# A change to a kernel

A Trainium2 kernel in Tile for eight cores. Each change is traced through the code before it is run; then its result is given, and at the end why.

## The inputs

From the reference program:

~~~python
kernel_name = 'mk_adaln_d1_jaxref_r4_11f3d8'
~~~

The reference program's inputs, by name, type and shape, before any split over the cores:

~~~text
L0_attn_hidden_states: bfloat16 [4, 1024, 512]
L0_attn_q_w: bfloat16 [512, 512]
L0_attn_q_b: bfloat16 [512]
L0_attn_k_w: bfloat16 [32, 512]
L0_attn_k_b: bfloat16 [32]
L0_attn_v_w: bfloat16 [32, 512]
L0_attn_v_b: bfloat16 [32]
L0_attn_o_w: bfloat16 [512, 512]
L0_attn_o_b: bfloat16 [512]
L0_ffn_SU_ug: bfloat16 [512]
L0_ffn_SU_dp: bfloat16 [2048]
L0_ffn_Wscale_ug: bfloat16 [4096]
L0_ffn_Wscale_dp: bfloat16 [512]
L0_ffn_W_up: bfloat16 [2048, 512]
L0_ffn_W_gate: bfloat16 [2048, 512]
L0_ffn_W_down: bfloat16 [512, 2048]
L0_c: bfloat16 [4, 512]
L0_wmod: bfloat16 [512, 3072]
~~~

## The kernel

This version passes the check below.

~~~python
import math
from contextlib import ExitStack
import ml_dtypes
import numpy as np
import concourse.bass as bass
from concourse import mybir
BF = mybir.dt.bfloat16
F32 = mybir.dt.float32
AF = mybir.ActivationFunctionType
OP = mybir.AluOpType
AX = mybir.AxisListType
def input_shard_spec():
    ab = ("core_a", "core_b")
    abh = ("core_a", "core_b", "hbm")
    return {
        "L0_attn_hidden_states": (ab, None, None),
        "L0_wmod": (None, abh),
        "L0_ffn_W_up": (abh, None),
        "L0_ffn_W_gate": (abh, None),
        "L0_ffn_W_down": (abh, None),
    }
def _had(n):
    h = np.array([[1.0]])
    while h.shape[0] < n:
        h = np.block([[h, h], [h, -h]])
    return h
def _consts():
    ident = np.eye(128)
    h128 = _had(128)
    a4 = np.zeros((128, 128))
    h4 = _had(4)
    for i in range(32):
        for c in range(4):
            for c2 in range(4):
                a4[i * 4 + c, c2 * 32 + i] = h4[c, c2]
    a16 = np.zeros((128, 128))
    h16 = _had(16)
    for d in range(8):
        for c in range(16):
            for c2 in range(16):
                a16[d * 16 + c, c2 * 8 + d] = h16[c, c2]
    k = np.arange(128)
    tri = (k[:, None] <= k[None, :]).astype(np.float64)
    return np.concatenate([ident, h128, a4, a16, tri], axis=1).astype(ml_dtypes.bfloat16)
def _flags():
    f = np.zeros((2, 128, 4))
    for p in range(2):
        for s in range(4):
            f[p, :, s] = 1.0 if (s % 2 == 1) == (p == 0) else 0.0
    return f.astype(ml_dtypes.bfloat16)
OWN = ([0, 3, 4, 7], [1, 2, 5, 6])
def kernel(tc, ins, outs):
    nc = tc.nc
    x_in = ins["L0_attn_hidden_states"]
    out = outs[0]
    pid = nc.partition_id()
    par = pid % 2
    cst_d = nc.inline_tensor(_consts(), name="cst_tab")
    flg_d = nc.inline_tensor(_flags(), name="flg_tab")
    with (
        ExitStack() as stack,
        tc.sbuf_pool(name="w", bufs=1) as P,
        tc.sbuf_pool(name="work", bufs=2) as W,
        tc.psum_pool(name="pS", bufs=2) as PS,
        tc.psum_pool(name="pA", bufs=1) as PA,
        tc.psum_pool(name="pM", bufs=3) as PM,
    ):
        def mm(name, dtype=F32, shape=None):
            return PM.tile(shape or [128, 512], dtype, name=name, tag="mm")
        cst = P.tile([128, 640], BF, name="cst")
        ident = cst[:, 0:128]
        h128 = cst[:, 128:256]
        a4 = cst[:, 256:384]
        a16 = cst[:, 384:512]
        tri = cst[:, 512:640]
        crow = P.tile([4, 512], BF, name="crow")
        wm = P.tile([128, 4, 384], BF, name="wm")
        xo = P.tile([128, 4, 512], BF, name="xo")
        xt = P.tile([128, 4, 512], BF, name="xt")
        kvw = P.tile([64, 512], BF, name="kvw")
        qw = P.tile([128, 4, 512], BF, name="qw", tag="t4")
        NR = 65
        rows = P.tile([NR, 128], BF, name="rows")
        vbr = P.tile([1, 32], BF, name="vbr")
        flg = P.tile([128, 4], BF, name="flg")
        raw = P.tile([128, 3, 8, 128], BF, name="raw", tag="t6")
        ow = P.tile([128, 4, 512], BF, name="ow")
        modx = P.tile([128, 8, 8], F32, name="modx")
        wug = [P.tile([128, 8, 2, 4, 128], BF, name=f"wug{h}") for h in range(2)]
        wdn = P.tile([128, 8, 16, 64], BF, name="wdn")
        gat = [P.tile([128, 8, 512], BF, name=f"gat{s}") for s in range(4)]
        cc = stack.enter_context(tc.collective(
            replica_groups=[list(range(8))],
            shared_outs=[modx[:], wug[0][:], wug[1][:], wdn[:]] + [g[:] for g in gat], sems=8))
        stack.enter_context(tc.manual_schedule(engines={
            mybir.EngineType.PE, mybir.EngineType.Activation, mybir.EngineType.DVE,
            mybir.EngineType.Pool, mybir.EngineType.SP}))
        ones = P.tile([128, 128], BF, name="ones")
        nc.vector.memset(ones[:], 1.0)
        warm = P.tile([128, 8], F32, name="warm")
        nc.scalar.activation(warm[:], ones[:, 0:8], AF.Tanh)
        mine_mod = P.tile([128, 8, 8], F32, name="mine_mod")
        nc.vector.memset(mine_mod[:], 0.0)
        vx = P.tile([128, 8, 33], BF, name="vx")
        vm = P.tile([128, 4, 33], BF, name="vm")
        nc.vector.memset(vx[:, :, 32:33], 1.0)
        mhalf = P.tile([128, 4], F32, name="mhalf")
        nc.vector.memset(mhalf[:], -0.5)
        own_t = [par, 3 - par, par + 4, 7 - par]
        oth_t = [1 - par, par + 2, 5 - par, par + 6]
        nc.sync.dma_start(out=crow[:], in_=ins["L0_c"][:, :])
        nc.sync.dma_start(out=cst[:], in_=cst_d[:, :])
        nc.sync.dma_start(out=wm[:], in_=ins["L0_wmod"].rearrange("(k p) n -> p k n", p=128))
        for s in range(4):
            nc.sync.dma_start(out=xo[:, s, :], in_=x_in[0, bass.ds(own_t[s] * 128, 128), :])
        nc.sync.dma_start(out=kvw[0:32, :], in_=ins["L0_attn_k_w"][:, :])
        nc.sync.dma_start(out=kvw[32:64, :], in_=ins["L0_attn_v_w"][:, :])
        nc.sync.dma_start(out=qw[:], in_=ins["L0_attn_q_w"].rearrange("(k p) n -> p k n", p=128))
        def raw_src(n):
            return ins[n][:, :].flatten().rearrange("(g q p) -> q g p", q=128, p=128)
        r0 = 0
        for n, k in (("L0_attn_q_b", 4), ("L0_ffn_SU_ug", 4), ("L0_ffn_SU_dp", 16), ("L0_attn_o_b", 4),
                     ("L0_ffn_Wscale_dp", 4), ("L0_ffn_Wscale_ug", 32)):
            q = nc.sync if k == 32 or n == "L0_ffn_SU_dp" else nc.gpsimd
            q.dma_start(out=rows[r0:r0 + k, :], in_=ins[n].rearrange("(c p) -> c p", p=128))
            r0 += k
        kb_row = ins["L0_attn_k_b"].rearrange("(o n) -> o n", o=1)
        nc.gpsimd.dma_start(out=rows[64:65, :].rearrange("o (g n) -> o g n", g=4),
                            in_=kb_row.unsqueeze(1).to_broadcast([1, 4, 32]))
        nc.sync.dma_start(out=vbr[:], in_=ins["L0_attn_v_b"].rearrange("(o n) -> o n", o=1))
        for s in range(4):
            nc.sync.dma_start(out=xt[:, s, :], in_=x_in[0, bass.ds(oth_t[s] * 128, 128), :])
        for h in range(2):
            for i, n in enumerate(("L0_ffn_W_up", "L0_ffn_W_gate")):
                nc.sync.dma_start(out=raw[:, i, 4 * h:4 * h + 4, :], in_=raw_src(n)[:, 4 * h:4 * h + 4, :])
        nc.sync.dma_start(out=raw[:, 2, :, :], in_=raw_src("L0_ffn_W_down"))
        nc.sync.dma_start(out=ow[:], in_=ins["L0_attn_o_w"].rearrange("(k p) n -> p k n", p=128))
        nc.sync.dma_start(out=flg[:], in_=flg_d[bass.ds(par, 1), :, :].rearrange("o p f -> p (o f)"))
        pcT = mm("pcT", BF, [128, 4, 4])
        for k in range(4):
            nc.tensor.transpose(pcT[:, k, :], crow[:, 128 * k:128 * k + 128], ident[0:4, 0:4])
        cth = P.tile([128, 4, 4], F32, name="cth")
        nc.scalar.activation(cth[:], pcT[:], AF.Tanh, scale=0.5)
        csT = P.tile([128, 4, 4, 2], BF, name="csT")
        nc.vector.scalar_tensor_tensor(csT[:], cth[:].unsqueeze(3).to_broadcast([128, 4, 4, 2]), 1.0,
                                       pcT[:].unsqueeze(3).to_broadcast([128, 4, 4, 2]), OP.add, OP.mult)
        pmod = mm("pmod", shape=[128, 3, 8])
        for j in range(3):
            for k in range(4):
                nc.tensor.matmul(pmod[:, j, :], wm[:, k, 128 * j:128 * j + 128], csT[:, k, :, :],
                                 start=(k == 0), stop=(k == 3))
        modc = P.tile([128, 24], F32, name="modc")
        SA, CA, GA, SB, CB, GB = (4 * v for v in range(6))
        class LN:
            def __init__(self, n):
                self.n = n
                self.mv = W.tile([128, 4, 2], F32, name="mv", bufs=3)
                self.rs = W.tile([128, 4], F32, name="rs", bufs=3)
                self.nm = W.tile([128, 4], F32, name="nm", bufs=3)
            def stat(self, i, src):
                st = W.tile([128, 6], F32, name="st", bufs=4)
                nc.vector.bn_stats(st[:], src)
                nc.vector.bn_aggr(self.mv[:, i, :], st[:])
            def root(self, a, b):
                ve = W.tile([128, 4], F32, name="ve", bufs=3)
                nc.vector.tensor_scalar(ve[:, a:b], self.mv[:, a:b, 1], 1e-5, 0.0, OP.add, OP.add)
                nc.gpsimd.tensor_tensor(out=self.rs[:, a:b], in0=ve[:, a:b], in1=mhalf[:, a:b], op=OP.pow)
            def neg(self, a, b):
                nc.vector.scalar_tensor_tensor(self.nm[:, a:b], self.mv[:, a:b, 0], -1.0, self.rs[:, a:b],
                                               OP.mult, OP.mult)
            def act(self, i, dst, src):
                nc.scalar.activation(dst, src, AF.Identity, bias=self.nm[:, i:i + 1], scale=self.rs[:, i:i + 1])
            def dve(self, i, dst, src):
                nc.vector.tensor_scalar(dst, src, self.mv[:, i, 0:1], self.rs[:, i:i + 1], OP.subtract, OP.mult)
        xn = P.tile([128, 8, 512], BF, name="xn", tag="t8a")
        hT = P.tile([128, 4, 1024], BF, name="hT", tag="t8b")
        lo, lt = LN(4), LN(4)
        lo.stat(0, xo[:, 0, :])
        nc.vector.tensor_scalar(mine_mod[:, :, 0:3], pmod[:].rearrange("p j s -> p s j"), 0.5, 0.0, OP.mult, OP.add)
        inc = cc.remote_dma_broadcast_einops(modx[:], mine_mod[:], remote_sem=cc.sems[0],
                                             rearrange="R p S f -> S p R f")
        cc.wait_inc(cc.sems[0], inc, acquire=[modx[:]])
        lo.stat(1, xo[:, 1, :])
        lo.root(0, 2)
        lo.stat(2, xo[:, 2, :])
        lo.stat(3, xo[:, 3, :])
        lo.root(2, 4)
        lo.dve(0, xn[:, 0, :], xo[:, 0, :])
        lo.dve(1, xn[:, 1, :], xo[:, 1, :])
        lo.dve(2, xn[:, 2, :], xo[:, 2, :])
        lo.dve(3, xn[:, 3, :], xo[:, 3, :])
        def heat(n):
            dum = mm("dum")
            for _ in range(n):
                nc.tensor.matmul(dum[:], ones[:], cst[:, 0:512], start=True, stop=True)
        qwT = P.tile([128, 4, 512], BF, name="qwT")
        kwT = P.tile([128, 4, 4, 32], BF, name="kwT")
        vwT = P.tile([128, 4, 32], BF, name="vwT")
        def qw_t(k):
            pt = mm("ptq", BF, [128, 1024])
            for o in range(4):
                nc.tensor.transpose(pt[:, 128 * o:128 * o + 128], qw[:, o, 128 * k:128 * k + 128], ident)
            nc.scalar.copy(qwT[:, k, :], pt[:, 0:512])
        heat(5)
        pk = mm("pk", BF, [128, 1024])
        for k in range(4):
            nc.tensor.transpose(pk[:, 64 * k:64 * k + 64], kvw[:, 128 * k:128 * k + 128], ident[0:64, 0:64])
        pkv = pk[:, 0:256].rearrange("p (k t f) -> p k t f", k=4, t=2)
        nc.scalar.copy(vwT[:], pkv[:, :, 1, :])
        nc.scalar.copy(kwT[:], pkv[:, :, 0, :].unsqueeze(2).to_broadcast([128, 4, 4, 32]))
        heat(3)
        for k in range(4):
            qw_t(k)
        prow = mm("prow", BF, [128, 1024])
        nc.tensor.transpose(prow[:, 0:NR], rows[:], ident[0:NR, 0:NR])
        cols = P.tile([128, NR], F32, name="cols")
        pvb = PA.tile([128, 32], F32, name="pvb", tag="pa")
        nc.tensor.matmul(pvb[:], ones[0:1, :], vbr[:], start=True, stop=True)
        vbb = P.tile([128, 32], F32, name="vbb")
        lt.stat(0, xt[:, 0, :])
        nc.vector.tensor_copy(out=cols[:], in_=prow[:, 0:NR])
        QB, SUG, SDP, OB, WSD, WSU, WSG, KB = 0, 4, 8, 24, 28, 32, 48, 64
        nc.vector.tensor_copy(out=vbb[:], in_=pvb[:])
        mine_dn = P.tile([128, 16, 64], BF, name="mine_dn")
        mine_ug = [P.tile([128, 2, 4, 128], BF, name=f"mine_ug{h}") for h in range(2)]
        def prep_ug(h):
            for i in range(2):
                p1 = mm("p1", shape=[128, 4, 128])
                for g in range(4):
                    nc.tensor.matmul(p1[:, g, :], raw[:, i, 4 * h + g, :], a4, start=True, stop=True)
                s1 = W.tile([128, 4, 4, 32], BF, name="s1")
                s1v, p1v = s1[:].rearrange("p c g i -> p g c i"), p1[:].rearrange("p g (c i) -> p g c i", c=4)
                if h == 0:
                    nc.scalar.copy(s1v, p1v)
                else:
                    nc.vector.tensor_copy(out=s1v, in_=p1v)
                yield
                p2 = mm("p2", shape=[128, 4, 128])
                nc.tensor.matmul(p2[:], h128, s1[:], start=True, stop=True)
                nc.vector.tensor_tensor(out=mine_ug[h][:, i, :, :], in0=p2[:],
                                        in1=sus[:, 0:4].unsqueeze(2).to_broadcast([128, 4, 128]), op=OP.mult)
                yield
            inc = cc.remote_dma_broadcast_einops(
                wug[h][:].rearrange("p r a c n -> p r (a c n)"), mine_ug[h][:].rearrange("p a c n -> p (a c n)"),
                remote_sem=cc.sems[1 + h], repeat="R p f -> S p R f")
            cc.wait_inc(cc.sems[1 + h], inc, acquire=[wug[h][:]])
            yield
        def prep_dn():
            for g4 in range(2):
                p1 = mm("p1", shape=[128, 4, 128])
                for g in range(4):
                    nc.tensor.matmul(p1[:, g, :], raw[:, 2, 4 * g4 + g, :], a16, start=True, stop=True)
                s1d = W.tile([128, 4, 128], BF, name="s1d")
                nc.vector.tensor_copy(out=s1d[:], in_=p1[:])
                yield
                p3 = mm("p3", shape=[128, 4, 16, 8])
                nc.tensor.matmul(p3[:], h128, s1d[:], start=True, stop=True)
                nc.vector.tensor_tensor(
                    out=mine_dn[:].rearrange("p c (g d) -> p g c d", d=8)[:, 4 * g4:4 * g4 + 4, :, :],
                    in0=p3[:],
                    in1=sus[:, 4:20].unsqueeze(1).unsqueeze(3).to_broadcast([128, 4, 16, 8]), op=OP.mult)
                yield
            inc = cc.remote_dma_broadcast_einops(
                wdn[:].rearrange("p r c n -> p r (c n)"), mine_dn[:].rearrange("p c n -> p (c n)"),
                remote_sem=cc.sems[3], repeat="R p f -> S p R f")
            cc.wait_inc(cc.sems[3], inc, acquire=[wdn[:]])
            yield
        qT = P.tile([128, 4, 512], BF, name="qT")
        kT = P.tile([128, 1024], BF, name="kT")
        def xn_t(half):
            pts = [PS.tile([128, 2, 512], BF, name="pth", tag="ps") for _ in range(2)]
            for s in range(4):
                for c in range(4):
                    nc.tensor.transpose(pts[c // 2][:, c % 2, 128 * s:128 * s + 128],
                                        xn[:, 4 * half + s, 128 * c:128 * c + 128], ident)
            return pts
        def h_evac(half, pts, act):
            for ch in range(4):
                dst, src = hT[:, ch, 512 * half:512 * half + 512], pts[ch // 2][:, ch % 2, :]
                if (ch < 2) == act:
                    if act:
                        nc.scalar.activation(dst, src, AF.Identity, bias=modc[:, SA + ch:SA + ch + 1],
                                             scale=modc[:, CA + ch:CA + ch + 1])
                    else:
                        nc.vector.tensor_scalar(dst, src, modc[:, CA + ch:CA + ch + 1],
                                                modc[:, SA + ch:SA + ch + 1], OP.mult, OP.add)
        def k_proj(half):
            pkk = PA.tile([128, 512], F32, name="pkk", tag="pa")
            for k in range(4):
                nc.tensor.matmul(pkk[:], kwT[:, k, :, :], hT[:, k, 512 * half:512 * half + 512],
                                 start=(k == 0), stop=(k == 3))
            yield
            nc.vector.tensor_scalar(kT[:, 512 * half:512 * half + 512], pkk[:], cols[:, KB:KB + 1], 0.0, OP.add, OP.add)
            yield
        def v_proj(half):
            pv = PA.tile([128, 4, 32], F32, name="pv", tag="pa")
            for s in range(4):
                for k in range(4):
                    t0 = 512 * half + 128 * s
                    nc.tensor.matmul(pv[:, s, :], hT[:, k, t0:t0 + 128], vwT[:, k, :], start=(k == 0), stop=(k == 3))
            nc.vector.tensor_tensor(out=vx[:, 4 * half:4 * half + 4, 0:32], in0=pv[:],
                                    in1=vbb[:].unsqueeze(1).to_broadcast([128, 4, 32]), op=OP.add)
        def q_proj(f):
            pq = mm("pq")
            for k in range(4):
                nc.tensor.matmul(pq[:], qwT[:, k, 128 * f:128 * f + 128], hT[:, k, 0:512],
                                 start=(k == 0), stop=(k == 3))
            nc.scalar.activation(qT[:, f, :], pq[:], AF.Identity, bias=cols[:, f:f + 1], scale=1.0)
        gates = P.tile([128, 2, 4], F32, name="gates")
        sgh = P.tile([128, 16], F32, name="sgh")
        wprod = P.tile([128, 16], F32, name="wprod")
        brow = P.tile([128, 2, 4], F32, name="brow")
        pt0 = xn_t(0)
        nc.vector.tensor_copy(out=modc[:].rearrange("p (r j) -> p r j", j=3), in_=modx[:, :, 0:3])
        for v in (CA, CB):
            nc.vector.tensor_scalar(modc[:, v:v + 4], modc[:, v:v + 4], 1.0, 0.0, OP.add, OP.add)
        h_evac(0, pt0, True)
        lt.stat(1, xt[:, 1, :])
        h_evac(0, pt0, False)
        sus = P.tile([128, 20], F32, name="sus")
        nc.vector.tensor_scalar(sus[:, 0:4], cols[:, SUG:SUG + 4], 1.0 / math.sqrt(512.0), 0.0, OP.mult, OP.add)
        nc.vector.tensor_scalar(sus[:, 4:20], cols[:, SDP:SDP + 16], 1.0 / math.sqrt(2048.0), 0.0, OP.mult, OP.add)
        G = nc.gpsimd
        for e, v in enumerate((GA, GB)):
            sg = W.tile([128, 4], F32, name="sg4")
            G.tensor_scalar(sg[:], modc[:, v:v + 4], 0.0, 0.0, OP.is_ge, OP.add)
            mg = W.tile([128, 4], F32, name="mg4")
            G.tensor_scalar(mg[:], modc[:, v:v + 4], 0.25, 0.0, OP.max, OP.add)
            ml = W.tile([128, 4], F32, name="ml4")
            G.tensor_scalar(ml[:], modc[:, v:v + 4], -0.25, 0.0, OP.min, OP.add)
            G.tensor_tensor(out=mg[:], in0=mg[:], in1=ml[:], op=OP.subtract)
            G.tensor_tensor(out=mg[:], in0=mg[:], in1=sg[:], op=OP.mult)
            G.tensor_tensor(out=gates[:, e, :], in0=mg[:], in1=ml[:], op=OP.add)
        G.tensor_tensor(out=brow[:, 0, :], in0=gates[:, 0, :], in1=cols[:, OB:OB + 4], op=OP.mult)
        G.tensor_tensor(out=brow[:, 1, :], in0=gates[:, 1, :], in1=cols[:, WSD:WSD + 4], op=OP.mult)
        gob = P.tile([128, 512], BF, name="gob")
        gb = P.tile([128, 512], F32, name="gb")
        woT = P.tile([128, 4, 512], BF, name="woT", tag="t4")
        xr = P.tile([128, 4, 512], BF, name="xr")
        def row_bcast(e, dst):
            dgs = []
            for o in range(4):
                dg = W.tile([128, 128], BF, name="dg", bufs=4)
                nc.gpsimd.tensor_scalar(dg[:], ident, brow[:, e, o:o + 1], 0.0, OP.mult, OP.add)
                dgs.append(dg)
            yield
            pb = mm("pb")
            for o in range(4):
                nc.tensor.matmul(pb[:, 128 * o:128 * o + 128], ones[:], dgs[o][:], start=True, stop=True)
            nc.vector.tensor_copy(out=dst[:], in_=pb[:])
            yield
        def xr_steps():
            for s in range(4):
                nc.gpsimd.tensor_tensor(out=xr[:, s, :], in0=xo[:, s, :], in1=gob[:], op=OP.add)
                yield
        def wo_steps():
            for o in range(4):
                nc.gpsimd.tensor_scalar(ow[:, o, :], ow[:, o, :], gates[:, 0, o:o + 1], 0.0, OP.mult, OP.add)
            yield
            for k in range(4):
                pt = mm("pto", BF, [128, 1024])
                for o in range(4):
                    nc.tensor.transpose(pt[:, 128 * o:128 * o + 128], ow[:, o, 128 * k:128 * k + 128], ident)
                nc.vector.tensor_copy(out=woT[:, k, :], in_=pt[:, 0:512])
                if k % 2:
                    yield
        ug1, pdn, wo, ro, rb, xrs = prep_ug(1), prep_dn(), wo_steps(), row_bcast(0, gob), row_bcast(1, gb), xr_steps()
        next(ro)
        ug0 = prep_ug(0)
        next(ug0)
        kp = k_proj(0)
        next(kp)
        lt.stat(2, xt[:, 2, :])
        q_proj(0)
        next(kp)
        lt.stat(3, xt[:, 3, :])
        lt.root(0, 4)
        next(ug0)
        q_proj(1)
        next(ug0)
        next(ro)
        lt.neg(0, 4)
        lt.dve(0, xn[:, 4, :], xt[:, 0, :])
        lt.dve(1, xn[:, 5, :], xt[:, 1, :])
        lt.act(2, xn[:, 6, :], xt[:, 2, :])
        lt.dve(3, xn[:, 7, :], xt[:, 3, :])
        next(wo)
        q_proj(2)
        next(ug0)
        q_proj(3)
        v_proj(0)
        pt1 = xn_t(1)
        h_evac(1, pt1, True)
        h_evac(1, pt1, False)
        next(ug0)
        kp = k_proj(1)
        next(kp)
        next(kp)
        v_proj(1)
        nc.gpsimd.tensor_tensor(out=vm[:], in0=vx[:, 4:8, :],
                                in1=flg[:].unsqueeze(2).to_broadcast([128, 4, 33]), op=OP.mult)
        nc.vector.tensor_scalar(sgh[:], cols[:, WSG:WSG + 16], 0.5, 0.0, OP.mult, OP.add)
        nc.vector.tensor_tensor(out=wprod[:], in0=sgh[:], in1=cols[:, WSU:WSU + 16], op=OP.mult)
        scale = 1.0 / math.sqrt(32.0)
        t8a = P.tile([128, 2, 4, 512], BF, name="t8a", tag="t8a")
        attn = t8a[:, 0, :, :]
        xn2 = t8a[:, 1, :, :]
        x1 = P.tile([128, 4, 512], BF, name="x1", tag="t8b")
        units = []
        for s in range(4):
            for gp in range(2):
                blocks = [("o", s), ("t", s)] + [(w, j) for j in range(s) for w in ("o", "t")]
                for b, (kind, j) in enumerate(blocks):
                    units.append((s, gp, kind, j, b == 0, b == len(blocks) - 1))
        ps_of, pt_of, pa_of = {}, {}, {}
        def qk(i):
            s, gp, kind, j, first, last = units[i]
            ps = PS.tile([128, 2, 4, 128], F32, name="ps", tag="ps")
            kc = 128 * j + (512 if kind == "t" else 0)
            for u in range(2):
                r = 32 * (2 * gp + u)
                nc.tensor.matmul(ps[:, u, :, :], kT[r:r + 32, kc:kc + 128], qT[r:r + 32, :, 128 * s:128 * s + 128],
                                 start=True, stop=True)
            ps_of[i] = ps
        def ex(i):
            s, gp, kind, j, first, last = units[i]
            pT = W.tile([128, 8, 128], BF, name="pT", bufs=5)
            nc.scalar.activation(pT[:], ps_of.pop(i)[:].rearrange("p u f q -> p (u f) q"), AF.Exp, scale=scale)
            if kind == "o" and j == s:
                nc.gpsimd.affine_select(out=pT[:], in_=pT[:], pattern=[[0, 8], [1, 128]], compare_op=OP.is_ge,
                                        fill=0.0, base=0, channel_multiplier=-1)
            pt_of[i] = pT
        def av(i):
            s, gp, kind, j, first, last = units[i]
            if first:
                pa_of[0] = PA.tile([128, 8, 33], F32, name="pa", tag="pa")
            pa, pT = pa_of[0], pt_of.pop(i)
            v = vx[:, j, :] if kind == "o" else (vm[:, j, :] if j == s else vx[:, 4 + j, :])
            for e in range(8):
                nc.tensor.matmul(pa[:, e, :], pT[:, e, :], v, start=(first and e == 0), stop=(last and e == 7),
                                 skip_group_check=True)
            if last:
                rc = W.tile([128, 8, 1], F32, name="rc")
                nc.vector.reciprocal(rc[:], pa[:, :, 32:33])
                for u in range(2):
                    nc.vector.tensor_tensor(
                        out=attn[:, s, :].rearrange("p (f g d) -> p g f d", g=4, d=32)[:, 2 * gp + u],
                        in0=pa[:, 4 * u:4 * u + 4, 0:32],
                        in1=rc[:, 4 * u:4 * u + 4, :].to_broadcast([128, 4, 32]), op=OP.mult)
        h2Ta = P.tile([128, 2, 4, 256], BF, name="h2Ta", tag="t6")
        def o_steps(s):
            pt = mm("pta", BF, [128, 1024])
            for k in range(4):
                nc.tensor.transpose(pt[:, 128 * k:128 * k + 128], attn[:, s, 128 * k:128 * k + 128], ident)
            aT = W.tile([128, 4, 128], BF, name="aT")
            nc.vector.tensor_copy(out=aT[:].rearrange("p k q -> p (k q)"), in_=pt[:, 0:512])
            yield
            po = mm("po")
            for k in range(4):
                nc.tensor.matmul(po[:], aT[:, k, :], woT[:, k, :], start=(k == 0), stop=(k == 3))
            nc.vector.tensor_tensor(out=x1[:, s, :], in0=po[:], in1=xr[:, s, :], op=OP.add)
            l = LN(1)
            l.stat(0, x1[:, s, :])
            l.root(0, 1)
            yield
            l.dve(0, xn2[:, s, :], x1[:, s, :])
            yield
            pt = mm("pt2", BF, [128, 4, 128])
            for k in range(4):
                nc.tensor.transpose(pt[:, k, :], xn2[:, s, 128 * k:128 * k + 128], ident)
            for k in range(4):
                nc.vector.tensor_scalar(h2Ta[:, s // 2, k, 128 * (s % 2):128 * (s % 2) + 128], pt[:, k, :],
                                        modc[:, CB + k:CB + k + 1], modc[:, SB + k:SB + k + 1], OP.mult, OP.add)
            yield
        gTa = P.tile([128, 2, 16, 256], BF, name="gTa", tag="t16")
        def up_steps(half):
            for mi in range(16):
                r, hf = mi % 8, mi // 8
                m = 2 * r + hf
                pf = mm("pf", shape=[128, 2, 256])
                for a in (1, 0):
                    for k in range(4):
                        nc.tensor.matmul(pf[:, a, :], wug[hf][:, r, a, k, :], h2Ta[:, half, k, :],
                                         start=(k == 0), stop=(k == 3))
                    if a == 1:
                        yield
                th = W.tile([128, 256], F32, name="th", bufs=3)
                nc.scalar.activation(th[:], pf[:, 1, :], AF.Tanh, scale=sgh[:, m:m + 1])
                z = W.tile([128, 256], BF, name="z", bufs=3)
                nc.vector.scalar_tensor_tensor(z[:], th[:], 1.0, pf[:, 1, :], OP.add, OP.mult)
                nc.vector.scalar_tensor_tensor(gTa[:, half, m, :], pf[:, 0, :], wprod[:, m:m + 1], z[:],
                                               OP.mult, OP.mult)
                yield
        def down(s):
            pd = mm("pd")
            for c in range(16):
                nc.tensor.matmul(pd[:], gTa[:, s // 2, c, 128 * (s % 2):128 * (s % 2) + 128], wdn[:, :, c, :],
                                 start=(c == 0), stop=(c == 15))
            y = W.tile([128, 512], F32, name="y", bufs=1)
            nc.vector.tensor_tensor(out=y[:], in0=pd[:], in1=gb[:], op=OP.mult)
            fin = W.tile([128, 512], BF, name="fin", bufs=2)
            nc.vector.tensor_tensor(out=fin[:], in0=y[:], in1=x1[:, s, :], op=OP.add)
            inc = cc.remote_dma_broadcast_einops(gat[s][:], fin[:], remote_sem=cc.sems[4 + s],
                                                 repeat="R p f -> S p R f")
            cc.wait_inc(cc.sems[4 + s], inc, acquire=[gat[s][:]])
            for p in range(2):
                t = OWN[p][s]
                nc.sync.dma_start(
                    out=out[:, 128 * t:128 * t + 128, :].rearrange("b p d -> p b d"),
                    in_=gat[s][:].rearrange("q (b t) d -> q t b d", t=2)[:, p, :, :])
        osteps = [o_steps(s) for s in range(4)]
        ups = up_steps(0)
        plan = {
            0: [ug1], 1: [ug1], 2: [ug1, xrs], 3: [wo, ug1], 4: [wo, ug1], 5: [xrs],
            6: [osteps[0]], 7: [osteps[0], xrs], 8: [pdn], 9: [osteps[0], pdn, xrs], 10: [osteps[0]], 11: [pdn],
            12: [pdn, pdn],
            14: [osteps[1], rb], 15: [rb, osteps[1]], 17: [osteps[1]], 18: [osteps[1]],
            26: [osteps[2]], 27: [osteps[2]], 29: [osteps[2]], 30: [osteps[2]],
        }
        acc = 0.0
        n = len(units)
        LAG = 2
        qk(0)
        for i in range(n + LAG):
            if i + 1 < n:
                qk(i + 1)
            if i < n:
                ex(i)
            for g in plan.get(i, []):
                next(g, None)
            if i >= 19:
                acc += 1.25
                while acc >= 1:
                    next(ups, None)
                    acc -= 1
            if i >= LAG:
                av(i - LAG)
        next(osteps[3])
        next(ups, None)
        next(ups, None)
        next(osteps[3])
        for _ in ups:
            pass
        next(osteps[3])
        down(0)
        next(osteps[3])
        down(1)
        for _ in up_steps(1):
            pass
        down(2)
        down(3)
~~~

## The check

Each version is built for the chip and then run in the instruction-level simulator with its race detector on. The run must end, and the outputs must be finite and agree with the reference within bounds. A version can fail by a data race, a semaphore race, a deadlock, NaN or inf, wrong values, a read of memory that it has not written, or a refusal by the build. The simulator fills memory that was never written with NaN and refuses most reads of bytes that still belong to an earlier tile. Tile gives a tile its slot at its first write; tiles of one tag take their slots in the order in which the code first writes them, while other ready work may be reordered; a deadlock over slots is found when the kernel is built.

## Change 1, to the kernel above

~~~diff
--- before.py
+++ after.py
@@ -315,7 +315,6 @@
         for v in (CA, CB):
             nc.vector.tensor_scalar(modc[:, v:v + 4], modc[:, v:v + 4], 1.0, 0.0, OP.add, OP.add)
         h_evac(0, pt0, True)
-        lt.stat(1, xt[:, 1, :])
         h_evac(0, pt0, False)
         sus = P.tile([128, 20], F32, name="sus")
         nc.vector.tensor_scalar(sus[:, 0:4], cols[:, SUG:SUG + 4], 1.0 / math.sqrt(512.0), 0.0, OP.mult, OP.add)
@@ -365,42 +364,41 @@
                 if k % 2:
                     yield
         ug1, pdn, wo, ro, rb, xrs = prep_ug(1), prep_dn(), wo_steps(), row_bcast(0, gob), row_bcast(1, gb), xr_steps()
-        next(ro)
         ug0 = prep_ug(0)
         next(ug0)
         kp = k_proj(0)
         next(kp)
+        lt.stat(1, xt[:, 1, :])
         lt.stat(2, xt[:, 2, :])
         q_proj(0)
         next(kp)
         lt.stat(3, xt[:, 3, :])
         lt.root(0, 4)
-        next(ug0)
         q_proj(1)
-        next(ug0)
-        next(ro)
         lt.neg(0, 4)
         lt.dve(0, xn[:, 4, :], xt[:, 0, :])
         lt.dve(1, xn[:, 5, :], xt[:, 1, :])
         lt.act(2, xn[:, 6, :], xt[:, 2, :])
         lt.dve(3, xn[:, 7, :], xt[:, 3, :])
+        next(ro)
         next(wo)
+        next(ug0)
         q_proj(2)
-        next(ug0)
-        q_proj(3)
-        v_proj(0)
         pt1 = xn_t(1)
         h_evac(1, pt1, True)
         h_evac(1, pt1, False)
         next(ug0)
+        q_proj(3)
+        v_proj(0)
         kp = k_proj(1)
         next(kp)
         next(kp)
-        v_proj(1)
-        nc.gpsimd.tensor_tensor(out=vm[:], in0=vx[:, 4:8, :],
-                                in1=flg[:].unsqueeze(2).to_broadcast([128, 4, 33]), op=OP.mult)
-        nc.vector.tensor_scalar(sgh[:], cols[:, WSG:WSG + 16], 0.5, 0.0, OP.mult, OP.add)
-        nc.vector.tensor_tensor(out=wprod[:], in0=sgh[:], in1=cols[:, WSU:WSU + 16], op=OP.mult)
+        def kv_rest():
+            v_proj(1)
+            nc.gpsimd.tensor_tensor(out=vm[:], in0=vx[:, 4:8, :],
+                                    in1=flg[:].unsqueeze(2).to_broadcast([128, 4, 33]), op=OP.mult)
+            nc.vector.tensor_scalar(sgh[:], cols[:, WSG:WSG + 16], 0.5, 0.0, OP.mult, OP.add)
+            nc.vector.tensor_tensor(out=wprod[:], in0=sgh[:], in1=cols[:, WSU:WSU + 16], op=OP.mult)
         scale = 1.0 / math.sqrt(32.0)
         t8a = P.tile([128, 2, 4, 512], BF, name="t8a", tag="t8a")
         attn = t8a[:, 0, :, :]
@@ -412,6 +410,7 @@
                 blocks = [("o", s), ("t", s)] + [(w, j) for j in range(s) for w in ("o", "t")]
                 for b, (kind, j) in enumerate(blocks):
                     units.append((s, gp, kind, j, b == 0, b == len(blocks) - 1))
+        order = [0, 2, 1, 3] + list(range(4, len(units)))
         ps_of, pt_of, pa_of = {}, {}, {}
         def qk(i):
             s, gp, kind, j, first, last = units[i]
@@ -447,7 +446,7 @@
                         out=attn[:, s, :].rearrange("p (f g d) -> p g f d", g=4, d=32)[:, 2 * gp + u],
                         in0=pa[:, 4 * u:4 * u + 4, 0:32],
                         in1=rc[:, 4 * u:4 * u + 4, :].to_broadcast([128, 4, 32]), op=OP.mult)
-        h2Ta = P.tile([128, 2, 4, 256], BF, name="h2Ta", tag="t6")
+        h2Ta = P.tile([128, 2, 4, 256], BF, name="h2Ta")
         def o_steps(s):
             pt = mm("pta", BF, [128, 1024])
             for k in range(4):
@@ -510,26 +509,32 @@
                     in_=gat[s][:].rearrange("q (b t) d -> q t b d", t=2)[:, p, :, :])
         osteps = [o_steps(s) for s in range(4)]
         ups = up_steps(0)
+        o = osteps
         plan = {
-            0: [ug1], 1: [ug1], 2: [ug1, xrs], 3: [wo, ug1], 4: [wo, ug1], 5: [xrs],
-            6: [osteps[0]], 7: [osteps[0], xrs], 8: [pdn], 9: [osteps[0], pdn, xrs], 10: [osteps[0]], 11: [pdn],
-            12: [pdn, pdn],
-            14: [osteps[1], rb], 15: [rb, osteps[1]], 17: [osteps[1]], 18: [osteps[1]],
-            26: [osteps[2]], 27: [osteps[2]], 29: [osteps[2]], 30: [osteps[2]],
+            0: [ug0, ro], 1: [ug0], 2: [xrs], 3: [ug1], 4: [wo], 5: [ug1, xrs], 6: [wo], 7: [ug1, o[0]],
+            9: [ug1, o[0], xrs], 10: [ug1], 11: [pdn, xrs], 12: [o[0]], 13: [o[0], pdn],
+            15: [o[1], pdn], 16: [rb], 17: [o[1], pdn], 18: [rb, pdn], 19: [o[1]], 20: [o[1]],
+            27: [o[2]], 29: [o[2]], 31: [o[2]], 32: [o[2]],
         }
         acc = 0.0
         n = len(units)
         LAG = 2
-        qk(0)
+        qk(order[0])
+        qk(order[1])
+        ex(order[0])
+        kv_rest()
         for i in range(n + LAG):
-            if i + 1 < n:
-                qk(i + 1)
-            if i < n:
-                ex(i)
-            for g in plan.get(i, []):
+            if 0 < i and i + 1 < n:
+                qk(order[i + 1])
+            if 0 < i < n:
+                ex(order[i])
+            steps = plan.get(i, [])
+            for g in steps:
                 next(g, None)
-            if i >= 19:
-                acc += 1.25
+            if i < 21 and len(steps) < 2:
+                heat(1)
+            if i >= 21:
+                acc += 1.5
                 while acc >= 1:
                     next(ups, None)
                     acc -= 1
~~~

### Trace

1. Hunks in order.
 a. `lt.stat(1, ...)` leaves the space between the two `h_evac(0, ...)` calls. It touches `lt.mv`, `st` and `xt`.
 b. The preamble is reordered: `next(ro)`, `next(ug0)`, `q_proj(3)`, `v_proj(0)` and `xn_t(1)` move. Tags `mm`, `pa`, `ps`, `s1` and `dg` are touched. The `v_proj(1)`, `vm`, `sgh` and `wprod` block becomes `kv_rest()`.
 c. A new list `order` swaps units 1 and 2.
 d. `h2Ta` loses `tag="t6"`, which it shared with `raw`.
 e. `plan` is rewritten, the first qk/ex pair is hoisted, `heat(1)` is added below i=21, and the `ups` pace becomes 1.5 from i=21.

2. LN move. `lt.stat(1)` now comes just before `lt.stat(2)`. `lt.root(0, 4)` reads `self.mv[:, a:b, 1]` after stats 0, 1, 2 and 3. `neg`, `dve` and `act` follow it. Tag `st` has 4 slots, each consumed at once by `bn_aggr`. All four columns of `mv` are written before the root reads them.

3. Does every generator still get all its steps? `prep_ug` has 2·2+1 = 5 steps, the fifth being the broadcast and `wait_inc`.
 - ug0: one at creation, one after `next(wo)`, one after `h_evac(1)`, then plan 0 and 1, making 5.
 - ug1: 3, 5, 7, 9, 10, making 5.
 - pdn: 11, 13, 15, 17, 18, making 5.
 - wo (3 steps): preamble, 4, 6.
 - ro: preamble, 0. rb: 16, 18. xrs: 2, 5, 9, 11.
 - o[0]: 7, 9, 12, 13. o[1]: 15, 17, 19, 20. o[2]: 27, 29, 31, 32.
 Each count matches, so semaphores `cc.sems[1]` to `[3]` are still each used by one broadcast and one wait.

4. ug0's second step reads `sus`, which is written before the generators are made. ro's first step reads `brow[:, 0]`, written by Pool earlier. Its second step writes `gob` at i=0, and xrs first reads it at i=2. All readers follow their writers.

5. Does the swapped order break `av`? Units 0 and 1 are s=0, gp=0 (o, t); 2 and 3 are gp=1. `av(i - LAG)` walks natural order, while `ex(order[i])` fills `pt_of`. At i=2, av(0) uses the pT made in the prologue. At i=3, av(1) uses the pT from ex(order[2]=1) at i=2. At i=4, av(2) uses ex(order[1]=2) from i=1. At i=5, av(3) uses that from i=3. From unit 4 on, order equals index. No `pop` meets a missing key. The single `pa` accumulator sees 0, 1, then 2, 3, so `first` and `last` still bracket each group.

6. First trips. The prologue issues qk(0), qk(2), ex(0). At i=0, `0 < i` skips both calls. At i=1: qk(order[2]=1), ex(2). At i=2: qk(3), ex(1). At i=39, ex(39) runs with no qk; i=40 and 41 have an av but no qk or ex. Every unit gets qk once and ex once.

7. Slots of `ps` (2 slots of 2 banks). qk(order[i+1]) needs the slot of order[i-1], whose `ex` was issued a trip earlier; at i=1 that is ex(0) in the prologue. qk(0) takes the slots after pt1's tiles, read out by both `h_evac(1)` calls. For `pT` (5 slots), the sixth, at i=5, needs unit 0's, read by av(0) at i=2. The seventh, at i=6, can take unit 1's, read by av(1) at i=3. No new tile waits on a later instruction.

8. Tag `pa`, one bank: pvb, pkk(0), pv(0), pkk(1), pv(1), then unit 0's pa at i=2. pkk(0) is evacuated by the second `next(kp)`, before `v_proj(0)`. pv(1) is evacuated within `kv_rest`. The sequence closes.

9. Tag `mm`, 3 banks. Only `pf` survives a yield; p1, p2, p3, pb, pto, pta, po and pt2 are evacuated in the step that writes them. `dum` has no reader. With one `pf` open, two banks remain for o[2]. PSUM totals 4+1+3 = 8 banks, as before. Could heat disturb the open av group? The Trainium skill's PSUM page says a clearing matmul clears its own 2 KiB bank, and `dum` lies in another bank from `pa`.

10. Moved operands of attention. qk(0) reads all four f of `qT`; `q_proj(3)` now follows `xn_t(1)` but precedes the prologue. `kT[:, 512:]` is written by the second k_proj, stepped twice before. `vm` and `vx[:, 4:8]` are written in `kv_rest`, before av(1) at i=3. `sgh` and `wprod` are written there too, and ups starts at 21. Does Pool's `vm` op behind unit 0's `affine_select` form a cycle? That select waits for ex(0), which waits only for qk(0). It does not.

11. Why `h2Ta` left `t6`: o[0]'s fourth step writes it at i=13, while pdn reads `raw[:, 2, 4 * g4 + g, :]` for g4=1 at i=15. With one slot that would block; the separate tile closes it. Space grows by 2·4·256·2 = 4096 bytes. The printed P tiles come to about 175,400 bytes, the largest being wug 32,768, gat 32,768, wdn 16,384 and gTa 16,384. Work tiles add about 24,600 (pT 10,240). About 200,000 bytes stands against the roughly 208 KiB (212,992) that the skill's SBUF page gives as usable, so about 13 KB is left.

12. Other shared tags. `t8b`: x1 is first written at i=9, and hT's last read is `v_proj(1)` in `kv_rest`. `t8a`: attn is first written at av(1), i=3, after `xn_t(1)` has read xn. `t4`: woT is written at i=4, long after qw's transposes. Each old tile's last reader is issued first.

13. o steps. attn[0] is complete at av(3), i=5; o[0] starts at 7. s=1 ends with unit 11 at i=13; o[1] starts at 15. s=2 ends with unit 23 at i=25; o[2] starts at 27. woT is complete at i=6, and o[0] reads it at 9. `xr` slices 0, 1 and 2 (i=2, 5, 9) precede their reads at 9, 17 and 29; slice 3 is written at 11.

14. ups reads `h2Ta[:, 0]`, complete at i=20 (o[1]'s fourth step), and begins at 21. Both wug waits are issued by i=10. Trips 21 to 41 give 31.5, hence 31 steps of 32. The tail's `next(ups, None)` calls and the `for` tolerate exhaustion. `down(0)` then finds gTa full, `gb` written at 18 and wdn acquired at 18.

15. Names: `o = osteps` is bound at kernel level, while inner functions' `o` is their own loop variable. No new operand is illegal: the ops are the same ones moved, and Pool touches no PSUM.

16. Weighing: no fault was found. The riskiest new access is `av` in natural order over pT tiles made in swapped order, closed by `order = [0, 2, 1, 3] + ...` with LAG 2. Next is the h2Ta write while `raw` is live, closed by dropping `tag="t6"`. The forecast is that it passes.

Verdict before the run: it passes the check (chance of passing: 88 in 100).

### Result

The version passed the check.

## Why change 1 passed

A near version deadlocked:

~~~text
concourse.bass_interp.DeadlockException: Deadlock detected!
Tile h2Ta_477 (needed by I-794, InstTensorScalarPtr from kernel.py::471) is waiting for a slot of tag 't6' of pool 'w' (bufs=1); all of that tag's slots are held by raw_126.
Tile pa_820 (needed by I-821, InstMatmult from kernel.py::439) is waiting for a slot of tag 'pa' (without tag= or offset=, a tile's tag is its name) of pool 'pA' (bufs=1); all of that tag's slots are held by pa_737.
If the tiles on a line above must be live at the same time, raise bufs= for their tag or give some of them another tag.
[cut]
~~~

From that version to this one:

~~~diff
--- before.py
+++ after.py
@@ -447,5 +447,5 @@
                         in0=pa[:, 4 * u:4 * u + 4, 0:32],
                         in1=rc[:, 4 * u:4 * u + 4, :].to_broadcast([128, 4, 32]), op=OP.mult)
-        h2Ta = P.tile([128, 2, 4, 256], BF, name="h2Ta", tag="t6")
+        h2Ta = P.tile([128, 2, 4, 256], BF, name="h2Ta")
         def o_steps(s):
             pt = mm("pta", BF, [128, 1024])
~~~

The place most likely to break is the first write of `h2Ta`. The new `plan` runs the fourth `o[0]` step, which writes it, at i=13. `pdn`'s third step, the last reader of `raw`, runs at i=15. `h2Ta = P.tile([128, 2, 4, 256], BF, name="h2Ta")` no longer shares `t6`, so that write needs no release of `raw`.

The near version differs only in `tag="t6"`. Its message says that `h2Ta_477` waits for `raw_126`, and `pa_820` for `pa_737`. By the code, `pa_737` is likely the tile of units 8 to 11 and `pa_820` that of unit 12. At i=13 `av(11)` ends the former, and its normalisation is queued on VectorE behind the `h2Ta` write. At i=14 `av(12)` needs the single `pa` slot, so TensorE never reaches the `raw` reads of i=15.

The earlier passing kernel had the tag and the same inversion: `h2Ta` at i=10, last `raw` read at i=11. It was protected because only `av(8)` took a `pa` slot between them, and the slot was released by `av(7)`'s normalisation at i=9, ahead of the `h2Ta` write.

The rule, one slot per `bufs=1` tag, comes from the message and the stated slot rule. The queue order is the code's, under `manual_schedule`.

On a chip. No chip run of this version is shown, and a pass in the simulator leaves that open.

The trace in hindsight. The forecast was right. Step 11 decided it: it found the write at i=13, the read at i=15 and the line that separates them. It did not follow the block into the `pa` slot. The inversion alone does not decide, since the earlier kernel had it and passed.

Step 11 is false in "Work tiles add about 24,600": the printed `W` tiles come to 26,608 bytes. With 175,364 in `P` the total is 201,972, so "about 13 KB is left" should be about 10 to 11 KB. The build's acceptance settles the space question. The run also settles the swapped unit order, ranked riskiest in step 16, for the simulator only.

To carry over. When a schedule change moves the first write of a tile that shares a `bufs=1` tag ahead of the old tile's last read, list what the reading engine must pass in between; a slot freed only by work queued behind that write closes a cycle.
